# A change to a kernel

A Trainium2 kernel in raw Bass. Each change is traced through the code before it is run; then its result is given, and at the end why.

## The inputs

From the reference program:

~~~python
kernel_name = 'mk_gnn_resnorm_d4_gnn_r32_b15f36'
~~~

The reference program's inputs, by name, type and shape:

~~~text
x: float32 [3125, 128]
src: int32 [100000]
dst: int32 [100000]
edge_attr_3: float32 [100000, 3]
edge_attr_4: float32 [100000, 4]
edge_attr_8: float32 [100000, 8]
node_type_4: int32 [3125]
L0_gnn_eps: float32 []
L0_gnn_W1: float32 [128, 128]
L0_gnn_b1: float32 [128]
L0_gnn_W2: float32 [128, 128]
L0_gnn_b2: float32 [128]
L0_gnn_gamma: float32 [128]
L0_gnn_beta: float32 [128]
L1_gnn_W_up_s: float32 [32, 32]
L1_gnn_W_up_v: float32 [32, 32]
L1_gnn_W_r1: float32 [8, 8]
L1_gnn_W_r2: float32 [8, 128]
L1_gnn_W_dn_s: float32 [64, 64]
L1_gnn_W_dn_v: float32 [64, 32]
L1_gnn_W_sk_s: float32 [4, 32, 64]
L1_gnn_W_sk_v: float32 [4, 32, 32]
L2_gnn_Wq: float32 [128, 128]
L2_gnn_bq: float32 [128]
L2_gnn_Wk: float32 [128, 128]
L2_gnn_bk: float32 [128]
L2_gnn_Wv: float32 [128, 128]
L2_gnn_bv: float32 [128]
L2_gnn_gamma: float32 [128]
L2_gnn_beta: float32 [128]
L3_gnn_W1: float32 [128, 128]
L3_gnn_as1: float32 [128]
L3_gnn_ad1: float32 [128]
L3_gnn_We1: float32 [3, 128]
L3_gnn_ae1: float32 [128]
L3_gnn_b1: float32 [128]
L3_gnn_g1: float32 [128]
L3_gnn_be1: float32 [128]
L3_gnn_W2: float32 [128, 128]
L3_gnn_as2: float32 [128]
L3_gnn_ad2: float32 [128]
L3_gnn_We2: float32 [3, 128]
L3_gnn_ae2: float32 [128]
L3_gnn_b2: float32 [128]
L3_gnn_g2: float32 [128]
L3_gnn_be2: float32 [128]
L3_gnn_W3: float32 [128, 128]
L3_gnn_as3: float32 [128]
L3_gnn_ad3: float32 [128]
L3_gnn_We3: float32 [3, 128]
L3_gnn_ae3: float32 [128]
L3_gnn_b3: float32 [128]
L3_gnn_g3: float32 [128]
L3_gnn_be3: float32 [128]
~~~

## The kernel

This version passes the check below. Parts that the changes do not touch are left out, as marked.

~~~python
from contextlib import ExitStack
from itertools import count as numbers
import concourse.bass as bass
from concourse import mybir
F32 = mybir.dt.float32
I32 = mybir.dt.int32
ALU = mybir.AluOpType
ACT = mybir.ActivationFunctionType
AX = mybir.AxisListType
NODES = 3125
EDGES = 100000
D = 128
LANES = 125
BLOCKS = NODES // LANES
PER_LANE = EDGES // LANES
SLOTS = 128
GROUP = 4
PAIR = 2
GROUP_PAIRS = GROUP // PAIR
MOST_PAIRS = (EDGES + BLOCKS * (PAIR * SLOTS - 1)) // (PAIR * SLOTS)
GROUPS = -(-MOST_PAIRS // GROUP_PAIRS)
PAIRS = GROUPS * GROUP_PAIRS
TILES = PAIRS * PAIR
RECORD = 16
CHUNK = 8
# ... lines 26 to 29 left out
RADIAL = 8
FAR = -1e30
# ... lines 32 to 41 left out
RING = 4
DEEP = 8
CREDIT = DEEP
REGISTERS = numbers()
def made(k):
    return k + (CREDIT + 1)
def free(k, ring=RING):
    return k + (CREDIT + 1 - ring)
# ... lines 50 to 58 left out
def in_steps(engine, count, stages, ring=RING):
    lead = -(-max(max(lag for lag, _ in stages), ring) // ring) * ring
    def step(n):
        for lag, stage in stages:
            if 0 <= n - lag < count:
                stage(n - lag, (n - lag) % ring, (n - lag) // ring)
    for n in range(lead):
        step(n)
    first, last = CREDIT + 1 - ring - max(lag for lag, _ in stages), CREDIT + ring
    names = {c: engine.alloc_register(f"count{next(REGISTERS)}") for c in range(max(first, CREDIT + 1 - lead), last + 1)}
    with engine.Fori(lead // ring, count // ring) as i:
        for c, register in names.items():
            engine.reg_mov(register, i * ring + c)
        for turn in range(ring):
            for lag, stage in stages:
                q = turn - lag
                stage(Turn(i, ring, q, names), q % ring, i + q // ring)
    for register in names.values():
        engine.free_register(register)
    for n in range(count // ring * ring, count + lead):
        step(n)
# ... lines 80 to 90 left out
    def sbuf(self, name, shape, dtype=F32):
        return self.stack.enter_context(self.nc.sbuf_tensor(f"{self.name}_{name}", shape, dtype))
# ... lines 93 to 102 left out
def row_of(vector, partitions):
    return vector.rearrange("(a n) -> a n", a=1).to_broadcast([partitions, vector.shape[0]])
def constants(nc, m):
    with Phase(nc, "constants") as ph:
        step, whole = ph.sem("step"), ph.sem("whole")
        ramp = ph.sbuf("ramp", [128, PAIRS], I32)
# ... lines 109 to 111 left out
        def _(pool):
            chain = Chain(pool, step)
            chain(pool.memset(m.ones[:, :], 1.0))
            chain(pool.memset(m.ident[:, :], 0.0))
            chain(pool.affine_select(out=m.ident[:, :], in_=m.ident[:, :], compare_op=ALU.not_equal, fill=1.0,
# ... lines 117 to 119 left out
            chain(pool.iota(ramp[:, :], pattern=[[1, PAIRS]], base=0, channel_multiplier=0))
            chain(pool.tensor_copy(m.ramp[:, :], ramp[:, :]))
# ... lines 122 to 127 left out
def put_in_order(nc, m, name, key, row, place, pair_block, runs=False):
    with Phase(nc, name) as ph:
# ... lines 130 to 153 left out
        def _(dve):
            chain = Chain(dve, step)
            chain(dve.tensor_scalar(first_node[:, :], m.ramp[0:LANES, 0:BLOCKS], float(LANES), None, ALU.mult))
# ... lines 157 to 186 left out
            with dve.Fori(0, BLOCKS) as b:
                dve.wait_ge(step, b * 3 + before)
                dve.tensor_scalar(inside[:, :], blk[:, :], m.ramp[0:LANES, ds(b, 1)], None, ALU.is_equal)\
# ... lines 190 to 195 left out
                dve.copy_predicated(out=position[:, :], mask=inside[:, :].bitcast(I32), data=count[:, :])\
# ... lines 197 to 205 left out
            with dve.Fori(0, BLOCKS - 1) as b:
                dve.wait_ge(step, b + before)
                dve.scalar_tensor_tensor(pair_blk[:, :], m.ramp[:, 0:PAIRS], pair_end[:, ds(b, 1)], pair_blk[:, :],
# ... lines 209 to 228 left out
def scatter_records(nc, m, name, table, width, row, parts, clear):
    steps = PER_LANE // CHUNK
    with Phase(nc, name) as ph:
# ... lines 232 to 235 left out
        index = ph.sbuf("index", [LANES, 2, CHUNK], I32)
# ... lines 237 to 239 left out
        def _(dve):
            dve.memset(clear[:, :], 0.0).then_inc(cleared, 1)
            def fill(k, s, used):
# ... lines 243 to 245 left out
                for first, n, source in mine["dve"]:
                    last = dve.tensor_copy(record[:, s, :, first:first + n], source[:, ds(k * CHUNK, CHUNK), :])
                last.then_inc(by_dve, 1)
            in_steps(dve, steps, [(0, fill)], 2)
        @block.scalar
        def _(act):
            def fill(k, s, used):
# ... lines 253 to 255 left out
                act.copy(index[:, s, :], row[:, ds(k * CHUNK, CHUNK)])
                for first, n, source in mine["act"]:
                    last = act.copy(record[:, s, :, first:first + n], source[:, ds(k * CHUNK, CHUNK), :])
                last.then_inc(by_act, 1)
            in_steps(act, steps, [(0, fill)], 2)
        @block.gpsimd
        def _(pool):
            pool.wait_ge(zeros_out, 16)
            def scatter(k, s, used):
# ... lines 265 to 268 left out
                for c in range(CHUNK):
                    pool.indirect_dma_start(
                        out=table[:, :], out_offset=bass.IndirectOffsetOnAxis(ap=index[:, s, c:c + 1], axis=0),
                        in_=record[:, s, c, :], in_offset=None).then_inc(scattered[s], 16)
            in_steps(pool, steps, [(0, scatter)], 2)
# ... lines 274 to 282 left out
def one_hots(dve, m, onehot, place):
    return dve.tensor_tensor(
        onehot, m.ramp[:, 1:1 + LANES].unsqueeze(1).to_broadcast([SLOTS, GROUP, LANES]),
        place.to_broadcast([SLOTS, GROUP, LANES]), ALU.is_equal)
def gathers(pool, table, rows, index, gathered):
    for j in range(GROUP):
        pool.indirect_dma_start(out=rows[:, j, :], out_offset=None, in_=table,
                                in_offset=bass.IndirectOffsetOnAxis(ap=index[:, j:j + 1], axis=0))\
            .then_inc(gathered, 16)
def index_stage(act, m, index, source, gathered, ready):
    def stage(k, s, used):
        if not is_new(used):
            act.wait_ge(gathered[s], used * (16 * GROUP))
            act.nop(nofuse=True)
        act.copy(index[:, s, :], source[:, ds(k * GROUP, GROUP)]).then_inc(ready, 1)
    return stage
def gather_stage(pool, table, rows, index, gathered, index_ready, rows_used, ring=RING):
    def stage(k, s, used):
        pool.wait_ge(index_ready, made(k))
# ... lines 302 to 304 left out
        gathers(pool, table, rows[:, s], index[:, s], gathered[s])
# ... lines 306 to 312 left out
def add_stage(dve, m, blocks, width, sums_of_pair, summed, first_added, added):
    def stage(k, s, used):
        for p in range(GROUP_PAIRS):
            b = dve.value_load(blocks[0:1, ds(k * GROUP_PAIRS + p, 1)], min_val=0, max_val=BLOCKS - 1)
# ... lines 317 to 319 left out
            dve.wait_ge(*((added, free(k, 1)) if p == 0 else (first_added, made(k))))
            dve.tensor_tensor(m.acc[:, ds(b, 1), 0:width], m.acc[:, ds(b, 1), 0:width], sums_of_pair(s % 2, p),
                              ALU.add).then_inc(first_added if p == 0 else added, 1)
    return stage
def sum_pairs(pe, left, right, sums_of_pair, s):
    for j in range(GROUP):
        last = pe.matmul(sums_of_pair(s % 2, j // PAIR), left(j), right(j), start=j % PAIR == 0,
                         stop=j % PAIR == PAIR - 1)
    return last
def sum_neighbours(nc, m, table):
    with Phase(nc, "gin") as ph:
        gathered = software_dma_sems(nc, m, ph, RING)
        index_ready, onehot_ready, summed, first_added, added, cleared = (
            ph.sem(x) for x in ("index_ready", "onehot_ready", "summed", "first_added", "added", "cleared"))
        index = ph.sbuf("index", [SLOTS, RING, GROUP], I32)
        rows = ph.sbuf("rows", [SLOTS, RING, GROUP, D])
        onehot = ph.sbuf("onehot", [SLOTS, RING, GROUP, LANES])
        sums = ph.psum("sums", [128, 2, 512])
        block = ph.block()
        def sums_of_pair(s, p):
            return sums[0:LANES, s, p * D:(p + 1) * D]
        @block.scalar
        def _(act):
            act.sem_inc(index_ready, CREDIT)
            in_steps(act, GROUPS, [(0, index_stage(act, m, index, m.sender, gathered, index_ready))])
        @block.gpsimd
        def _(pool):
            in_steps(pool, GROUPS, [(0, gather_stage(pool, table, rows, index, gathered, index_ready, summed))])
        @block.tensor
        def _(pe):
            pe.sem_inc(summed, CREDIT)
            def sum_tiles(k, s, used):
                pe.wait_ge(gathered[s], used * (16 * GROUP) + 16 * GROUP)
                pe.wait_ge(onehot_ready, made(k))
                pe.wait_ge(added, free(k, 2))
                sum_pairs(pe, lambda j: onehot[:, s, j, :], lambda j: rows[:, s, j, :], sums_of_pair, s)\
                    .then_inc(summed, 1)
            in_steps(pe, GROUPS, [(0, sum_tiles)])
        @block.vector
        def _(dve):
            dve.memset(m.acc[:, :, 0:D], 0.0).then_inc(cleared, 1)
            dve.wait_ge(cleared, 1)
            for s in (onehot_ready, first_added, added):
                dve.sem_inc(s, CREDIT)
            in_steps(dve, GROUPS, [
                (0, match_stage(dve, m, onehot, m.record, onehot_ready, summed)),
                (1, add_stage(dve, m, m.receiver_block, D, sums_of_pair, summed, first_added, added)),
            ])
def per_node(vector):
    return vector.unsqueeze(2).to_broadcast([LANES, BLOCKS, D])
def per_column(row):
    return row.unsqueeze(1).to_broadcast([LANES, BLOCKS, D])
# ... lines 372 to 397 left out
def gin_nodes(nc, m, x, eps, w1, b1, w2, b2, gamma, beta):
    with Phase(nc, "gin_nodes") as ph:
# ... lines 400 to 422 left out
        def _(dve):
# ... lines 424 to 440 left out
            in_steps(dve, BLOCKS, [(0, copy_z), (1, add_out)], 2)
# ... lines 442 to 448 left out
        def _(pe):
# ... lines 450 to 452 left out
            def turn(b, s, used):
                pe.wait_ge(z_copied, made(b))
                pe.wait_ge(zt_ready, free(b, 2))
                pe.transpose(turned[:, s, 0:LANES], z[:, s, :], m.ident[0:LANES, 0:LANES]).then_inc(z_turned, 1)
# ... lines 457 to 464 left out
            in_steps(pe, BLOCKS, [(0, turn), (0, first), (0, second)], 2)
        @block.scalar
        def _(act):
# ... lines 468 to 478 left out
            in_steps(act, BLOCKS, [(0, copy_zt), (0, relu)], 2)
            norms.roots(act)
def projections(ph, name, src, weights, width, out_banks, evacuate, evacuator):
# ... lines 482 to 489 left out
    def dve(e, m):
# ... lines 491 to 502 left out
        in_steps(e, BLOCKS, [(0, copy)] + [(1, take)] * (evacuator == "dve"), 2)
        if evacuator == "dve":
            e.wait_ge(taken, made(BLOCKS - 1))
    def act(e, m):
# ... lines 507 to 517 left out
        in_steps(e, BLOCKS, [(0, copy_xt)] + [(1, take)] * (evacuator == "act"), 2)
    def pe(e, m):
        e.sem_inc(turned_done, CREDIT)
        e.sem_inc(multiplied, CREDIT)
        def turn(b, s, used):
            e.wait_ge(copied, made(b))
            e.wait_ge(xt_ready, free(b, 2))
            for c in range(chunks):
                last = e.transpose(turned[:, s, c * LANES:(c + 1) * LANES], x[:, s, c, :], m.ident[0:LANES, 0:LANES])
            last.then_inc(turned_done, 1)
        def multiply(b, s, used):
            e.wait_ge(xt_ready, made(b))
            e.wait_ge(taken, free(b, out_banks))
            for piece in range(pieces):
                low, high = 512 * piece, min(512 * piece + 512, width)
                for c in range(chunks):
                    last = e.matmul(outs[0:LANES, s % out_banks, piece, 0:high - low], xt[:, s, c, :],
                                    weights[c][:, low:high], start=c == 0, stop=c == chunks - 1)
            last.then_inc(multiplied, 1)
        in_steps(e, BLOCKS, [(0, turn), (0, multiply)], 2)
# ... lines 538 to 582 left out
def equivariant_sources(nc, m, table):
    with Phase(nc, "equivariant_sources") as ph:
# ... lines 585 to 589 left out
        def evacuate(b, s, outs):
            e = holder["dve"]
            e.tensor_scalar(up[:, ds(b, 1), :], outs[:, 0, 0:D], MUL ** -0.5, None, ALU.mult)
            for z in range(SPECIES):
# ... lines 594 to 596 left out
                for first, end, at in pieces:
                    values = outs[:, at // 512, at % 512:at % 512 + end - first]
                    target = m.skip[:, ds(b, 1), first:end]
                    if z == 0:
                        last = e.tensor_scalar(target, values, m.is_species[:, ds(b, 1), z], None, ALU.mult)
                    else:
                        last = e.scalar_tensor_tensor(target, values, m.is_species[:, ds(b, 1), z], target, ALU.mult,
                                                      ALU.add)
                if z < SPECIES - 1:
                    last.then_inc(part, 1)
                    e.wait_ge(part, b * (SPECIES - 1) + (z + 1))
                    e.nop(nofuse=True)
            return last
# ... lines 610 to 627 left out
def equivariant_messages(nc, m, table):
    with Phase(nc, "equivariant") as ph:
        gathered = software_dma_sems(nc, m, ph, RING)
        (index_ready, onehot_ready, record_ready, record_turned, turned_ready, hidden_summed, hidden_ready,
         weights_made, products, parts, messages_ready, summed, added, cleared) = (
            ph.sem(x) for x in ("index_ready", "onehot_ready", "record_ready", "record_turned", "turned_ready",
                                "hidden_summed", "hidden_ready", "weights_made", "products", "parts",
                                "messages_ready", "summed", "added", "cleared"))
        first_added = ph.sem("first_added")
        index = ph.sbuf("index", [SLOTS, RING, GROUP], I32)
        rows = ph.sbuf("rows", [SLOTS, RING, GROUP, D])
        onehot = ph.sbuf("onehot", [SLOTS, RING, GROUP, LANES])
        record = ph.sbuf("record", [SLOTS, RING, GROUP, RECORD])
# ... lines 641 to 649 left out
        sums = ph.psum("sums", [128, 2, GROUP_PAIRS, 2 * D])
        block = ph.block()
        def sums_of_pair(s, p):
            return sums[0:LANES, s, p, :]
        @block.scalar
        def _(act):
            for s in (index_ready, record_ready, turned_ready, hidden_ready):
# ... lines 657 to 665 left out
            def silu(k, s, used):
                act.wait_ge(hidden_summed, made(k))
                act.wait_ge(weights_made, free(k, 2))
                act.activation(hidden[:, s % 2, :], hidden_sum[0:GROUP * RADIAL, 0, 0:SLOTS], ACT.Silu,
                               scale=RADIAL ** -0.5).then_inc(hidden_ready, 1)
            in_steps(act, GROUPS, [(0, index_stage(act, m, index, m.sender, gathered, index_ready)),
                                   (1, copy_record), (1, copy_turned), (1, silu)])
        @block.gpsimd
        def _(pool):
            in_steps(pool, GROUPS, [(0, gather_stage(pool, table, rows, index, gathered, index_ready, products))])
        @block.tensor
        def _(pe):
            for s in (record_turned, hidden_summed, weights_made, summed):
                pe.sem_inc(s, CREDIT)
            def turn_record(k, s, used):
# ... lines 681 to 683 left out
                pe.transpose(radial[0:GROUP * RECORD, 0, 0:SLOTS], record[:, s, :, :].rearrange("p j w -> p (j w)"),
                             m.ident[:, :]).then_inc(record_turned, 1)
# ... lines 686 to 696 left out
            def sum_tiles(k, s, used):
                pe.wait_ge(messages_ready, made(k))
                pe.wait_ge(onehot_ready, made(k))
                pe.wait_ge(added, free(k, 2))
                sum_pairs(pe, lambda j: onehot[:, s, j, :], lambda j: message[:, s % 2, j, :], sums_of_pair, s)\
                    .then_inc(summed, 1)
            in_steps(pe, GROUPS, [(1, turn_record), (1, hide), (1, make_weights), (3, sum_tiles)])
        @block.vector
        def _(dve):
            dve.memset(m.acc[:, :, :], 0.0).then_inc(cleared, 1)
            dve.wait_ge(cleared, 1)
            for s in (onehot_ready, products, messages_ready, first_added, added):
                dve.sem_inc(s, CREDIT)
            def messages(k, s, used):
# ... lines 711 to 713 left out
                y = record[:, s, :, 5:8].unsqueeze(3).to_broadcast([SLOTS, GROUP, 3, MUL])
                w_ss, w_vs, w_vt, w_st = (weight[:, p, :, MUL * n:MUL * (n + 1)] for n in range(4))
                halves = message[:, p, :, 2 * MUL:].rearrange("p j (i h k) -> p j i h k", i=3, h=2)
                dve.wait_ge(gathered[s], used * (16 * GROUP) + 16 * GROUP)
# ... lines 718 to 733 left out
                dve.tensor_tensor(halves[:, :, :, 1, :], scalar_vt[:, p, :, :].unsqueeze(2).to_broadcast(
                    [SLOTS, GROUP, 3, MUL]), y, ALU.mult)
                dve.tensor_tensor(halves[:, :, :, 0, :], vectors, w_vs.unsqueeze(2).to_broadcast(
# ... lines 737 to 741 left out
            in_steps(dve, GROUPS, [
                (2, match_stage(dve, m, onehot, m.record, onehot_ready, summed)),
                (3, messages),
                (4, add_stage(dve, m, m.receiver_block, 2 * D, sums_of_pair, summed, first_added, added)),
# ... lines 746 to 785 left out
def attention_weights(nc, m, wq, bq, wk, bk, wv, bv):
    with Phase(nc, "attention_weights") as ph:
# ... lines 788 to 797 left out
        def _(pe):
            pe.wait_ge(loaded, 96)
            for n in range(3):
                last = pe.transpose(bank[:, n * D:(n + 1) * D], raw[:, n, :], m.ident[:, :])
            last.then_inc(turned, 1)
# ... lines 803 to 834 left out
def attention_messages(nc, m, table):
    wide = D + HEADS
    with Phase(nc, "attention") as ph:
        gathered = software_dma_sems(nc, m, ph, RING)
        (index_ready, onehot_ready, onehot_turned, turned_ready, queries_ready, parts, scores_ready, exp_ready,
         messages_ready, summed, added, cleared) = (
            ph.sem(x) for x in ("index_ready", "onehot_ready", "onehot_turned", "turned_ready", "queries_ready",
                                "parts", "scores_ready", "exp_ready", "messages_ready", "summed", "added", "cleared"))
        index = ph.sbuf("index", [SLOTS, RING, GROUP], I32)
        rows = ph.sbuf("rows", [SLOTS, RING, GROUP, 2 * D])
        onehot = ph.sbuf("onehot", [SLOTS, RING, GROUP, LANES])
        turned = ph.sbuf("turned", [LANES, RING, GROUP, SLOTS])
        product = ph.sbuf("product", [SLOTS, 2, GROUP, D])
        score = ph.sbuf("score", [SLOTS, 2, GROUP, HEADS])
        message = ph.sbuf("message", [SLOTS, RING, GROUP, wide])
        turned_bank = ph.psum("turned_bank", [128, GROUP, SLOTS])
        query_bank = ph.psum("query_bank", [128, 2, GROUP, D])
        sums = ph.psum("sums", [128, 2, 512])
        first_added = ph.sem("first_added")
        block = ph.block()
        def sums_of_pair(s, p):
            return sums[0:LANES, s, p * wide:(p + 1) * wide]
        @block.scalar
        def _(act):
            for s in (index_ready, turned_ready, exp_ready):
                act.sem_inc(s, CREDIT)
            def copy_turned(k, s, used):
                act.wait_ge(onehot_turned, made(k))
                act.wait_ge(queries_ready, free(k))
                act.copy(turned[:, s, :, :], turned_bank[0:LANES, :, :]).then_inc(turned_ready, 1)
            def exponentials(k, s, used):
# ... lines 866 to 868 left out
            in_steps(act, GROUPS, [(0, index_stage(act, m, index, m.receiver, gathered, index_ready)),
                                   (1, copy_turned), (2, exponentials)])
        @block.gpsimd
        def _(pool):
            in_steps(pool, GROUPS, [(0, gather_stage(pool, table, rows, index, gathered, index_ready,
                                                     messages_ready))])
        @block.tensor
        def _(pe):
            for s in (onehot_turned, queries_ready, summed):
                pe.sem_inc(s, CREDIT)
            def turn(k, s, used):
                pe.wait_ge(onehot_ready, made(k))
                pe.wait_ge(turned_ready, free(k, 1))
                for j in range(GROUP):
                    last = pe.transpose(turned_bank[0:LANES, j, :], onehot[:, s, j, :], m.ident[:, :])
                last.then_inc(onehot_turned, 1)
            def queries(k, s, used):
                for j in range(GROUP):
                    if j % PAIR == 0:
                        b = pe.value_load(m.sender_block[0:1, ds(k * GROUP_PAIRS + j // PAIR, 1)], min_val=0,
# ... lines 889 to 894 left out
                    last = pe.matmul(query_bank[:, s % 2, j, :], turned[:, s, j, :], m.query[:, ds(b, 1), :],
                                     start=True, stop=True)
                last.then_inc(queries_ready, 1)
            def sum_tiles(k, s, used):
                pe.wait_ge(messages_ready, made(k))
                pe.wait_ge(added, free(k, 2))
                sum_pairs(pe, lambda j: onehot[:, s, j, :], lambda j: message[:, s, j, :], sums_of_pair, s)\
                    .then_inc(summed, 1)
            in_steps(pe, GROUPS, [(1, turn), (1, queries), (3, sum_tiles)])
        @block.vector
        def _(dve):
            dve.memset(m.acc[:, :, 0:wide], 0.0).then_inc(cleared, 1)
            dve.wait_ge(cleared, 1)
            for s in (onehot_ready, scores_ready, messages_ready, first_added, added):
                dve.sem_inc(s, CREDIT)
            def scores(k, s, used):
                p = s % 2
                dve.wait_ge(gathered[s], used * (16 * GROUP) + 16 * GROUP)
# ... lines 913 to 928 left out
            def messages(k, s, used):
                dve.wait_ge(exp_ready, made(k))
                dve.nop(nofuse=True)
                dve.tensor_tensor(message[:, s, :, 0:D].rearrange("p j (h c) -> p j h c", h=HEADS),
                                  rows[:, s, :, D:2 * D].rearrange("p j (h c) -> p j h c", h=HEADS),
                                  message[:, s, :, D:wide].unsqueeze(3).to_broadcast([SLOTS, GROUP, HEADS, HEAD]),
                                  ALU.mult).then_inc(messages_ready, 1)
            in_steps(dve, GROUPS, [
                (1, match_stage(dve, m, onehot, m.sender_place, onehot_ready, summed)),
                (2, scores), (3, messages),
                (4, add_stage(dve, m, m.sender_block, wide, sums_of_pair, summed, first_added, added)),
            ])
def attention_nodes(nc, m, gamma, beta):
    with Phase(nc, "attention_nodes") as ph:
# ... lines 943 to 952 left out
        def _(dve):
# ... lines 954 to 957 left out
            for h in range(HEADS):
                at = slice(h * HEAD, (h + 1) * HEAD)
                chain(dve.tensor_tensor(r[:, :, at], m.acc[:, :, at],
                                        m.acc[:, :, D + h:D + h + 1].to_broadcast([LANES, BLOCKS, HEAD]), ALU.mult))
# ... lines 962 to 971 left out
WIDE = D + 2
def edge_logits(nc, m, layers):
    with Phase(nc, "edge_logits") as ph:
# ... lines 975 to 990 left out
        def _(dve):
# ... lines 992 to 995 left out
            for n in range(3):
                chain(dve.tensor_scalar(diagonal[:, n, :], m.ident[0:3, 0:3], factor[:, n:n + 1], None, ALU.mult))
# ... lines 998 to 1009 left out
            chain(dve.tensor_scalar(empty[:, :], m.record[:, :, 1], 0.0, FAR, ALU.is_equal, ALU.mult))
# ... lines 1011 to 1017 left out
            pe.matmul(bank[:, 0, 0:9], m.ones[0:3, :], diagonal[:, :, :].rearrange("p n a -> p (n a)"), start=True,
                      stop=True).then_inc(spread, 1)
            pe.wait_ge(asked, 2)
            pe.matmul(bank[0:LANES, 1, 0:3], m.ones[:, 0:LANES], total[:, :], start=True, stop=True)\
                .then_inc(spread, 1)
def gat_sources(nc, m, source, w, a_src, a_dst, table):
    with Phase(nc, f"gat{m.layer}_sources") as ph:
        stored, loaded, step, h_done = ph.sem("stored"), ph.sem("loaded"), ph.sem("step"), ph.sem("h_done")
        w_t = ph.sbuf("w", [D, D])
        a_src_t, a_dst_t = ph.sbuf("a_src", [LANES, D]), ph.sbuf("a_dst", [LANES, D])
        product = ph.sbuf("product", [LANES, BLOCKS, D])
        by_block = ph.sbuf("by_block", [BLOCKS, LANES])
        bank = ph.psum("bank", [128, 2, 512])
        al_d_ready, turned, copied, al_d_spread = (
            ph.sem(x) for x in ("al_d_ready", "turned", "copied", "al_d_spread"))
        block = ph.block()
        holder = {}
        def evacuate(b, s, outs):
            return holder["dve"].tensor_copy(m.h[:, ds(b, 1), 0:D], outs[:, 0, 0:D])
        dve_steps, act_steps, pe_steps = projections(ph, "h", source, [w_t], D, 2, evacuate, "dve")
        @block.vector
        def _(dve):
            holder["dve"] = dve
            chain = Chain(dve, step)
            dve_steps(dve, m)
            dve.wait_ge(loaded, 48)
            chain(dve.memset(m.h[:, :, D:D + 1], 1.0))
            chain(dve.memset(m.node_terms[:, 0:1, :], FAR))
            for a, target, done in ((a_src_t, m.h[:, :, D + 1], h_done), (a_dst_t, m.al_d[:, :], al_d_ready)):
                chain(dve.tensor_tensor(product[:, :, :], m.h[:, :, 0:D], per_column(a[:, :]), ALU.mult))
                chain(dve.tensor_reduce(target, product[:, :, :], AX.X, ALU.add))
                dve.sem_inc(done, 1)
            dve.wait_ge(turned, 1)
            chain(dve.tensor_copy(by_block[:, :], bank[0:BLOCKS, 0, 0:LANES]))
            dve.sem_inc(copied, 1)
            dve.wait_ge(al_d_spread, 1)
            chain(dve.tensor_copy(m.node_terms[:, 1:1 + PAIRS, 1], bank[0:LANES, 1, 0:PAIRS]))
        @block.scalar
        def _(act):
            act_steps(act, m)
        @block.tensor
        def _(pe):
            pe.wait_ge(loaded, 48)
            pe_steps(pe, m)
            pe.wait_ge(al_d_ready, 1)
            pe.transpose(bank[0:BLOCKS, 0, 0:LANES], m.al_d[:, :], m.ident[0:LANES, 0:LANES]).then_inc(turned, 1)
            pe.wait_ge(copied, 1)
            pe.matmul(bank[0:LANES, 1, 0:PAIRS], by_block[:, :], m.pair_is[:, :], start=True, stop=True)\
                .then_inc(al_d_spread, 1)
        @block.sync
        def _(sp):
            sp.dma_start(w_t[:, :], w).then_inc(loaded, 16)
            sp.dma_start(a_src_t[:, :], row_of(a_src, LANES)).then_inc(loaded, 16)
            sp.dma_start(a_dst_t[:, :], row_of(a_dst, LANES)).then_inc(loaded, 16)
            sp.wait_ge(h_done, 1)
            sp.dma_start(table.rearrange("(b p) f -> p b f", p=LANES), m.h[:, :, :]).then_inc(stored, 16)
            sp.wait_ge(stored, 16)
def gat_messages(nc, m, table):
    with Phase(nc, f"gat{m.layer}") as ph:
        gathered = software_dma_sems(nc, m, ph, DEEP)
        (index_ready, other_ready, other_turned, turned_ready, source_ready, masked_ready, masked_turned, found,
         with_al_d, found_alpha, top_ready, first_drop, drop_ready, scale_ready, terms_spread, edge_sum, edge_alpha,
         shift_ready, exp_ready, weighted_ready, summed, first_added, added, stored, cleared, tops_out) = (
            ph.sem(x) for x in (
                "index_ready", "other_ready", "other_turned", "turned_ready", "source_ready", "masked_ready",
                "masked_turned", "found", "with_al_d", "found_alpha", "top_ready", "first_drop", "drop_ready",
                "scale_ready", "terms_spread", "edge_sum", "edge_alpha", "shift_ready", "exp_ready",
# ... lines 1085 to 1091 stand in the diff
        source = ph.sbuf("source", [SLOTS, RING, GROUP])
        alpha = ph.sbuf("alpha", [SLOTS, 2, GROUP])
        weight = ph.sbuf("weight", [SLOTS, 2, GROUP])
        top = ph.sbuf("top", [LANES, 2, GROUP_PAIRS])
        drop = ph.sbuf("drop", [LANES, 2, GROUP_PAIRS])
        scale = ph.sbuf("scale", [LANES, RING, GROUP_PAIRS])
        run = ph.sbuf("run", [LANES, RING, GROUP_PAIRS, D + 1])
        turned_bank = ph.psum("turned_bank", [128, GROUP, SLOTS])
        masked_bank = ph.psum("masked_bank", [128, GROUP, SLOTS])
        terms_bank = ph.psum("terms_bank", [128, 2, 512])
        sums = ph.psum("sums", [128, 2, 512])
        block = ph.block()
        def sums_of_pair(s, p):
            return sums[0:LANES, s, p * (D + 1):(p + 1) * (D + 1)]
        def spread(s):
            return terms_bank[:, s, 0:2 * GROUP].rearrange("p (j t) -> p j t", t=2)
        @block.scalar
        def _(act):
            for s in (index_ready, turned_ready, scale_ready, exp_ready, stored):
                act.sem_inc(s, CREDIT)
            def turn_over(k, s, used):
                s = s % RING
                act.wait_ge(other_turned, made(k))
                act.wait_ge(terms_spread, free(k))
                act.activation(turned[:, s, :, :], turned_bank[0:LANES, :, :], ACT.Copy, bias=1.0, scale=-1.0)\
                    .then_inc(turned_ready, 1)
            def scales(k, s, used):
                act.wait_ge(drop_ready, made(k))
                act.wait_ge(added, free(k))
                act.activation(scale[:, s % RING, :], drop[:, s % 2, :], ACT.Exp).then_inc(scale_ready, 1)
            def exponentials(k, s, used):
                act.wait_ge(shift_ready, made(k))
                act.activation(weight[:, s % 2, :], weight[:, s % 2, :], ACT.Exp).then_inc(exp_ready, 1)
            def store(k, s, used):
                for p in range(GROUP_PAIRS):
                    b = act.value_load(m.receiver_block[0:1, ds(k * GROUP_PAIRS + p, 1)], min_val=0,
                                       max_val=BLOCKS - 1)
                    if p == 0:
                        act.wait_ge(added, made(k))
                        act.nop(nofuse=True)
                        act.wait_ge(stored, free(k, 1))
                        act.nop(nofuse=True)
                        act.copy(m.acc[:, ds(b, 1), 0:D + 1], run[:, s % RING, p, :]).then_inc(tops_out, 1)
                    else:
                        act.wait_ge(tops_out, k + 1)
# ... lines 1137 to 1144 stand in the diff
                act.copy(m.top[:, ds(b, 1)], m.node_terms[:, ds(end, 1), 0]).then_inc(tops_out, 1)
            act.wait_ge(tops_out, GROUPS + BLOCKS)
        @block.gpsimd
        def _(pool):
            in_steps(pool, GROUPS, [(0, gather_stage(pool, table, rows, index, gathered, index_ready, summed, DEEP))],
                     DEEP)
        @block.tensor
        def _(pe):
            for s in (other_turned, masked_turned, terms_spread, summed):
                pe.sem_inc(s, CREDIT)
            def turn(k, s, used):
# ... lines 1156 to 1162 stand in the diff
                pe.wait_ge(found, free(k, 1))
                for j in range(GROUP):
                    last = pe.transpose(masked_bank[0:LANES, j, :], masked[:, s % 2, j, :], m.ident[:, :])
                last.then_inc(masked_turned, 1)
            def spread_terms(k, s, used):
                pe.wait_ge(top_ready, made(k))
                pe.wait_ge(turned_ready, made(k))
                pe.wait_ge(shift_ready, free(k, 2))
                pe.nop(nofuse=True)
                for j in range(GROUP):
                    last = pe.matmul(spread(s % 2)[:, j, :], turned[:, s % RING, j, :],
                                     m.node_terms[:, ds(k * GROUP_PAIRS + (1 + j // PAIR), 1), :], start=True,
                                     stop=True)
                last.then_inc(terms_spread, 1)
            def sum_tiles(k, s, used):
                pe.wait_ge(weighted_ready, made(k))
# ... lines 1179 to 1185 stand in the diff
            dve.memset(run[:, RING - 1, GROUP_PAIRS - 1, :], 0.0).then_inc(cleared, 1)
            dve.memset(m.node_terms[:, 0:1, :], FAR).then_inc(cleared, 1)
            dve.wait_ge(cleared, 3)
            for s in (other_ready, source_ready, masked_ready, found, with_al_d, found_alpha, top_ready, first_drop,
                      drop_ready, edge_sum, edge_alpha, shift_ready, weighted_ready, first_added, added):
                dve.sem_inc(s, CREDIT)
            def wait(sem, value):
# ... lines 1193 to 1201 stand in the diff
                wait(gathered[s], used * (16 * GROUP) + 16 * GROUP)
                dve.tensor_tensor(source[:, s % RING, :], rows[:, s, :, D + 1],
# ... lines 1204 to 1212 stand in the diff
                wait(masked_turned, made(k))
                dve.tensor_reduce(top[:, s % 2, :], masked_bank[0:LANES, :, :].rearrange(
                    "p (q j) s -> p q (j s)", q=GROUP_PAIRS), AX.X, ALU.max).then_inc(found, 1)
            def add_al_d(k, s, used):
                wait(found, made(k))
                dve.tensor_tensor(top[:, s % 2, :], top[:, s % 2, :],
                                  m.node_terms[:, ds(k * GROUP_PAIRS + 1, GROUP_PAIRS), 1], ALU.add)\
                    .then_inc(with_al_d, 1)
            def rectify_found(k, s, used):
                wait(with_al_d, made(k))
                dve.scalar_tensor_tensor(top[:, s % 2, :], top[:, s % 2, :], 0.2, top[:, s % 2, :], ALU.mult,
                                         ALU.max).then_inc(found_alpha, 1)
            def run_top(k, s, used):
                wait(found_alpha, made(k))
                dve.tensor_tensor_scan(m.node_terms[:, ds(k * GROUP_PAIRS + 1, GROUP_PAIRS), 0],
                                       m.reset[0:LANES, ds(k * GROUP_PAIRS, GROUP_PAIRS)], top[:, s % 2, :],
                                       m.node_terms[:, ds(k * GROUP_PAIRS, 1), 0], ALU.add, ALU.max)\
                    .then_inc(top_ready, 1)
            def drops(k, s, used):
                wait(top_ready, made(k))
                wait(scale_ready, free(k, 2))
                for p in range(GROUP_PAIRS):
                    dve.scalar_tensor_tensor(drop[:, s % 2, p:p + 1], m.node_terms[:, ds(k * GROUP_PAIRS + p, 1), 0],
                                             m.reset[0:LANES, ds(k * GROUP_PAIRS + p, 1)],
                                             m.node_terms[:, ds(k * GROUP_PAIRS + (p + 1), 1), 0], ALU.add,
                                             ALU.subtract).then_inc(first_drop if p == 0 else drop_ready, 1)
            def edge_sums(k, s, used):
                wait(terms_spread, made(k))
                dve.tensor_tensor(alpha[:, s % 2, :], source[:, s % RING, :], spread(s % 2)[:, :, 1], ALU.add)\
                    .then_inc(edge_sum, 1)
            def edge_alphas(k, s, used):
                wait(edge_sum, made(k))
                dve.scalar_tensor_tensor(alpha[:, s % 2, :], alpha[:, s % 2, :], 0.2, alpha[:, s % 2, :], ALU.mult,
                                         ALU.max).then_inc(edge_alpha, 1)
            def shifts(k, s, used):
                wait(edge_alpha, made(k))
                dve.tensor_tensor(weight[:, s % 2, :], alpha[:, s % 2, :], spread(s % 2)[:, :, 0], ALU.subtract)\
                    .then_inc(shift_ready, 1)
# ... lines 1251 to 1272 stand in the diff
            ph.sem(n) for n in ("loaded", "step", "asked", "answered", "stored", "x_done"))
        totals_asked, totals_ready = ph.sem("totals_asked"), ph.sem("totals_ready")
        bias_t, gamma_t, beta_t = (ph.sbuf(n, [LANES, D]) for n in ("bias", "gamma", "beta"))
        own, peak, inverse = (ph.sbuf(n, [LANES, BLOCKS]) for n in ("own", "peak", "inverse"))
        drop = ph.sbuf("drop", [LANES, 2, BLOCKS])
        column = ph.sbuf("column", [LANES, D])
        mean, inv_std, std = (ph.sbuf(n, [LANES, D]) for n in ("mean", "inv_std", "std"))
        square = ph.sbuf("square", [LANES, BLOCKS, D])
        norms = Norms(ph, [1e-5]) if x_out is not None else None
        bank = ph.psum("bank", [128, 512])
        block = ph.block()
        @block.sync
        def _(sp):
            for tile, source in ((bias_t, bias), (gamma_t, gamma), (beta_t, beta)):
                sp.dma_start(tile[:, :], row_of(source, LANES)).then_inc(loaded, 16)
            if x_out is not None:
                sp.wait_ge(x_done, 1)
                sp.dma_start(x_out.rearrange("(b p) f -> p b f", p=LANES), m.x[:, :, :]).then_inc(stored, 16)
                sp.wait_ge(stored, 16)
        @block.vector
        def _(dve):
            chain = Chain(dve, step)
            t = target[:, :, 0:D]
            sums, exps, tops = m.acc[:, :, 0:D], m.acc[:, :, D], m.top[:, :]
            chain(dve.tensor_tensor(own[:, :], m.h[:, :, D + 1], m.al_d[:, :], ALU.add))
            chain(dve.tensor_scalar(own[:, :], own[:, :], m.mean_logit[:, m.layer:m.layer + 1], None, ALU.add))
            chain(dve.scalar_tensor_tensor(own[:, :], own[:, :], 0.2, own[:, :], ALU.mult, ALU.max))
            chain(dve.tensor_tensor(peak[:, :], own[:, :], tops, ALU.max))
            chain(dve.tensor_tensor(drop[:, 0, :], tops, peak[:, :], ALU.subtract))
            chain(dve.tensor_tensor(drop[:, 1, :], own[:, :], peak[:, :], ALU.subtract))
            dve.sem_inc(asked, 1)
            dve.wait_ge(answered, 1)
            chain(dve.tensor_tensor(exps, exps, drop[:, 0, :], ALU.mult))
            chain(dve.tensor_tensor(exps, exps, drop[:, 1, :], ALU.add))
            chain(dve.tensor_scalar(exps, exps, 1e-16, None, ALU.add))
            chain(dve.reciprocal(inverse[:, :], exps))
            chain(dve.tensor_tensor(drop[:, 0, :], drop[:, 0, :], inverse[:, :], ALU.mult))
            chain(dve.tensor_tensor(drop[:, 1, :], drop[:, 1, :], inverse[:, :], ALU.mult))
            chain(dve.tensor_tensor(sums, sums, per_node(drop[:, 0, :]), ALU.mult))
            chain(dve.tensor_tensor(square[:, :, :], m.h[:, :, 0:D], per_node(drop[:, 1, :]), ALU.mult))
            chain(dve.tensor_tensor(t, sums, square[:, :, :], ALU.add))
            dve.wait_ge(loaded, 48)
            chain(dve.tensor_tensor(t, t, per_column(bias_t[:, :]), ALU.add))
            chain(dve.scalar_tensor_tensor(t, t, 0.01, t, ALU.mult, ALU.max))
            chain(dve.tensor_reduce(column[:, :], t.rearrange("p b f -> p f b"), AX.X, ALU.add))
            dve.sem_inc(totals_asked, 1)
            dve.wait_ge(totals_ready, 1)
            chain(dve.tensor_scalar(mean[:, :], bank[0:LANES, 0:D], 1.0 / NODES, None, ALU.mult))
            chain(dve.tensor_tensor(t, t, per_column(mean[:, :]), ALU.subtract))
            chain(dve.tensor_tensor(square[:, :, :], t, t, ALU.mult))
            chain(dve.tensor_reduce(column[:, :], square[:, :, :].rearrange("p b f -> p f b"), AX.X, ALU.add))
            dve.sem_inc(totals_asked, 1)
            dve.wait_ge(totals_ready, 2)
            chain(dve.tensor_scalar(inv_std[:, :], bank[0:LANES, D:2 * D], 1.0 / NODES, 1e-5, ALU.mult, ALU.add))
            dve.sem_inc(asked, 1)
            dve.wait_ge(answered, 2)
            chain(dve.reciprocal(inv_std[:, :], std[:, :]))
            chain(dve.tensor_tensor(inv_std[:, :], inv_std[:, :], gamma_t[:, :], ALU.mult))
            chain(dve.tensor_tensor(t, t, per_column(inv_std[:, :]), ALU.mult))
            chain(dve.tensor_tensor(t, t, per_column(beta_t[:, :]), ALU.add))
            if x_out is not None:
                chain(dve.tensor_tensor(m.x[:, :, :], m.x[:, :, :], t, ALU.add))
                norms.normalize(dve, chain, m.x[:, :, :])
                dve.sem_inc(x_done, 1)
        @block.scalar
        def _(act):
# ... lines 1339 to 1352 left out
def gnn(nc, x, src, dst, edge_attr_3, edge_attr_4, edge_attr_8, node_type_4, *rest, stop=99, dump=None):
    *w, out = rest
    stack = ExitStack()
    with stack:
        m = Memory()
        m.kept = stack
        def sbuf(name, shape, dtype=F32):
            return stack.enter_context(nc.sbuf_tensor(name, shape, dtype))
        m.ident = sbuf("ident", [128, 128])
        m.ones = sbuf("ones", [128, 128])
        m.earlier = sbuf("earlier", [128, 128])
        m.ramp = sbuf("ramp", [128, PAIRS])
        m.lane = sbuf("lane", [128, 1])
        m.record = sbuf("records", [SLOTS, TILES, RECORD])
        m.sender = sbuf("sender", [SLOTS, TILES], I32)
# ... lines 1368 to 1393 left out
        with ExitStack() as layer:
            def own(name, shape, dtype=F32):
                return layer.enter_context(nc.sbuf_tensor(name, shape, dtype))
# ... lines 1397 to 1402 left out
            sources = nc.dram_tensor("equivariant_table", [NODES, D], F32, kind="Internal").ap()
            equivariant_weights(nc, m, *w[7:15], node_type_4)
            equivariant_sources(nc, m, sources)
            equivariant_messages(nc, m, sources)
# ... lines 1407 to 1409 left out
        with ExitStack() as layer:
            m.qkv = layer.enter_context(nc.sbuf_tensor("qkv", [D, 3 * D], F32))
            m.qkv_bias = layer.enter_context(nc.sbuf_tensor("qkv_bias", [LANES, 3 * D], F32))
            m.query = layer.enter_context(nc.sbuf_tensor("query", [LANES, BLOCKS, D], F32))
            sources = nc.dram_tensor("attention_table", [NODES, 2 * D], F32, kind="Internal").ap()
            attention_weights(nc, m, *w[15:21])
            attention_sources(nc, m, sources)
            attention_messages(nc, m, sources)
# ... lines 1418 to 1429 left out
        for m.layer, (wn, a_src, a_dst, _, _, bias, gamma, beta) in enumerate(gat):
            sources = nc.dram_tensor(f"gat_table{m.layer}", [NODES, WIDE], F32, kind="Internal").ap()
            gat_sources(nc, m, m.x if m.layer == 0 else gat_in, wn, a_src, a_dst, sources)
            gat_messages(nc, m, sources)
            gat_nodes(nc, m, gat_in, bias, gamma, beta, out if m.layer == 2 else None)
def edge_records(nc, m, ph, table, row, place, src, edge_attr_3, edge_attr_4, edge_attr_8):
# ... lines 1436 to 1452 left out
    scatter_records(nc, m, "scatter_by_receiver", table, RECORD, row, [
        (0, 1, src_f[:, :].unsqueeze(2)),
        (1, 1, place[:, :].unsqueeze(2)),
# ... lines 1456 to 1459 left out
    with Phase(nc, "sender_index") as last:
        copied = last.sem("copied")
        block = last.block()
        @block.vector
        def _(dve):
            dve.tensor_copy(m.sender[:, :], m.record[:, :, 0]).then_inc(copied, 1)
            dve.wait_ge(copied, 1)
def sender_records(nc, m, ph, table, row, place, dst):
# ... lines 1468 to 1480 left out
    scatter_records(nc, m, "scatter_by_sender", table, 2, row, [
        (0, 1, dst_f[:, :].unsqueeze(2)),
        (1, 1, place[:, :].unsqueeze(2)),
    ], m.sender_place[:, :, :].rearrange("p t w -> p (t w)"))
    with Phase(nc, "receiver_index") as last:
        copied = last.sem("copied")
        block = last.block()
# ... lines 1488 to 1505 left out
~~~

## The check

Each version is built for the chip and then run in the instruction-level simulator with its race detector on. The run must end, and the outputs must be finite and agree with the reference within bounds. A version can fail by a data race, a semaphore race, a deadlock, NaN or inf, wrong values, a read of memory that it has not written, or a refusal by the build. The simulator fills memory that was never written with NaN and refuses most reads of bytes that still belong to an earlier tile.

## Change 1, to the kernel above

~~~diff
--- before.py
+++ after.py
@@ -1085,7 +1085,7 @@
                 "weighted_ready", "summed", "first_added", "added", "stored", "cleared", "tops_out"))
         index = ph.sbuf("index", [SLOTS, DEEP, GROUP], I32)
         rows = ph.sbuf("rows", [SLOTS, DEEP, GROUP, WIDE])
-        other = ph.sbuf("other", [SLOTS, RING, GROUP, LANES])
+        other = ph.sbuf("other", [SLOTS, DEEP, GROUP, LANES])
         turned = ph.sbuf("turned", [LANES, RING, GROUP, SLOTS])
         masked = ph.sbuf("masked", [SLOTS, 2, GROUP, LANES])
         weighted = ph.sbuf("weighted", [SLOTS, 2, GROUP, LANES])
@@ -1137,8 +1137,8 @@
                         act.nop(nofuse=True)
                         act.copy(m.acc[:, ds(b, 1), 0:D + 1], run[:, s % RING, p, :]).then_inc(stored, 1)
             act.wait_ge(cleared, 3)
-            in_steps(act, GROUPS, [(3, exponentials), (0, index_stage(act, m, index, m.sender, gathered, index_ready)),
-                                   (0, turn_over), (2, scales), (5, store)], DEEP)
+            in_steps(act, GROUPS, [(0, index_stage(act, m, index, m.sender, gathered, index_ready)),
+                                   (0, turn_over), (6, store), (3, exponentials), (2, scales)], DEEP)
             act.wait_ge(top_ready, made(GROUPS - 1))
             with act.Fori(0, BLOCKS) as b:
                 end = act.value_load(m.pairs_end[0:1, ds(b, 1)], min_val=0, max_val=PAIRS)
@@ -1156,7 +1156,7 @@
                 pe.wait_ge(other_ready, made(k))
                 pe.wait_ge(turned_ready, free(k, 1))
                 for j in range(GROUP):
-                    last = pe.transpose(turned_bank[0:LANES, j, :], other[:, s % RING, j, :], m.ident[:, :])
+                    last = pe.transpose(turned_bank[0:LANES, j, :], other[:, s, j, :], m.ident[:, :])
                 last.then_inc(other_turned, 1)
             def turn_masked(k, s, used):
                 pe.wait_ge(masked_ready, made(k))
@@ -1179,7 +1179,7 @@
                 pe.wait_ge(added, free(k, 2))
                 sum_pairs(pe, lambda j: weighted[:, s % 2, j, :], lambda j: rows[:, s, j, 0:D + 1], sums_of_pair, s)\
                     .then_inc(summed, 1)
-            in_steps(pe, GROUPS, [(4, sum_tiles), (2, spread_terms), (1, turn_masked), (0, turn)], DEEP)
+            in_steps(pe, GROUPS, [(0, turn), (1, turn_masked), (4, sum_tiles), (2, spread_terms)], DEEP)
         @block.vector
         def _(dve):
             dve.memset(m.acc[:, :, 0:D + 1], 0.0).then_inc(cleared, 1)
@@ -1193,9 +1193,9 @@
                 dve.wait_ge(sem, value)
                 dve.nop(nofuse=True)
             def match(k, s, used):
-                wait(other_turned, free(k))
+                wait(other_turned, free(k, DEEP))
                 dve.tensor_tensor(
-                    other[:, s % RING, :, :], m.ramp[:, 1:1 + LANES].unsqueeze(1).to_broadcast([SLOTS, GROUP, LANES]),
+                    other[:, s, :, :], m.ramp[:, 1:1 + LANES].unsqueeze(1).to_broadcast([SLOTS, GROUP, LANES]),
                     m.record[:, ds(k * GROUP, GROUP), 1:2].to_broadcast([SLOTS, GROUP, LANES]), ALU.not_equal)\
                     .then_inc(other_ready, 1)
             def sources(k, s, used):
@@ -1204,9 +1204,8 @@
                                   m.edge_logit[:, m.layer, ds(k * GROUP, GROUP)], ALU.add).then_inc(source_ready, 1)
             def mask(k, s, used):
                 wait(source_ready, made(k))
-                wait(other_ready, made(k))
                 wait(masked_turned, free(k, 2))
-                dve.scalar_tensor_tensor(masked[:, s % 2, :, :], other[:, s % RING, :, :], FAR,
+                dve.scalar_tensor_tensor(masked[:, s % 2, :, :], other[:, s, :, :], FAR,
                                          source[:, s % RING, :].unsqueeze(2).to_broadcast([SLOTS, GROUP, LANES]),
                                          ALU.mult, ALU.add).then_inc(masked_ready, 1)
             def find(k, s, used):
@@ -1251,22 +1250,25 @@
             def weigh(k, s, used):
                 wait(exp_ready, made(k))
                 wait(summed, free(k, 2))
-                dve.scalar_tensor_tensor(weighted[:, s % 2, :, :], other[:, s % RING, :, :], 0.0,
+                dve.scalar_tensor_tensor(weighted[:, s % 2, :, :], other[:, s, :, :], 0.0,
                                          weight[:, s % 2, :].unsqueeze(2).to_broadcast([SLOTS, GROUP, LANES]),
                                          ALU.is_equal, ALU.mult).then_inc(weighted_ready, 1)
-            def accumulate(k, s, used):
-                s4 = s % RING
+            def add_first(k, s, used):
+                wait(added, free(k, 1))
                 wait(summed, made(k))
                 wait(scale_ready, made(k))
                 wait(stored, free(k))
-                for p in range(GROUP_PAIRS):
-                    wait(*((added, free(k, 1)) if p == 0 else (first_added, made(k))))
-                    old = run[:, (s4 - 1) % RING, GROUP_PAIRS - 1, :] if p == 0 else run[:, s4, p - 1, :]
-                    dve.scalar_tensor_tensor(run[:, s4, p, :], old, scale[:, s4, p:p + 1], sums_of_pair(s % 2, p),
-                                             ALU.mult, ALU.add).then_inc(first_added if p == 0 else added, 1)
+                dve.scalar_tensor_tensor(run[:, s % RING, 0, :], run[:, (s - 1) % RING, GROUP_PAIRS - 1, :],
+                                         scale[:, s % RING, 0:1], sums_of_pair(s % 2, 0), ALU.mult, ALU.add)\
+                    .then_inc(first_added, 1)
+            def add_second(k, s, used):
+                wait(first_added, made(k))
+                dve.scalar_tensor_tensor(run[:, s % RING, 1, :], run[:, s % RING, 0, :], scale[:, s % RING, 1:2],
+                                         sums_of_pair(s % 2, 1), ALU.mult, ALU.add).then_inc(added, 1)
             in_steps(dve, GROUPS, [
-                (2, find), (3, edge_sums), (2, add_al_d), (3, edge_alphas), (2, rectify_found), (3, shifts),
-                (2, run_top), (1, sources), (2, drops), (1, mask), (0, match), (3, weigh), (4, accumulate)], DEEP)
+                (1, sources), (2, find), (0, match), (2, add_al_d), (3, edge_sums), (1, mask), (2, rectify_found),
+                (3, edge_alphas), (4, weigh), (2, run_top), (3, shifts), (5, add_first), (2, drops),
+                (5, add_second)], DEEP)
 def gat_nodes(nc, m, target, bias, gamma, beta, x_out=None):
     with Phase(nc, f"gat{m.layer}_nodes") as ph:
         loaded, step, asked, answered, stored, x_done = (
~~~

### Trace

1. Hunks in order.
 - `other` in SBUF goes from `RING` (4) to `DEEP` (8) slots.
 - The ACT stage list is reordered, and `store` moves from lag 5 to 6.
 - `turn` reads `other[:, s]`, and the PE list is reordered.
 - `match` writes `other[:, s]` and waits `other_turned` at `free(k, DEEP)`.
 - `mask` reads `other[:, s]` and loses `wait(other_ready, made(k))`.
 - `weigh` reads `other[:, s]` and moves from lag 3 to 4.
 - `accumulate` (lag 4) splits into `add_first` and `add_second` (lag 5), and the DVE list is reordered.

2. Space. `other` grows from 4·4·125·4 = 8000 to 16000 bytes per partition. The phase's printed large tiles are then rows 16640, other 16000, turned 8192, masked 4000, weighted 4000 and run 4128, about 53 KB. Several persistent tiles are left out, so the total cannot be formed. PSUM is untouched: 1 + 1 + 2 + 2 banks.

3. Trip counts. `MOST_PAIRS` = 106375 // 256 = 415, so `GROUPS` = 208, or 26 turns of 8. The lead is 8 and the tail is steps 208 to 215; lags 5 and 6 finish at 212 and 213. `Turn` is left out. Does a lag of 5 or 6 need a count outside `names`, which here covers 1 to 17? `stored` at k+5 with q = −5 asks for 0, and `tops_out` at k+1 with q = −6 asks for −5. The old `store`, at lag 5, already asked for −4 with the same lower bound of 1, and the equivariant `add_stage` (ring 4, lag 4) asks for 4 where the bound is 5. Counts below the bound are therefore already served.

4. `other` reuse. `match(k)` writes slot k % 8 after `other_turned >= k+1`, which is the count for `turn(k-8)`. For k = 8 the wait is 9 = `made(0)`. The other readers of that slot are `mask(k-8)` at DVE step k−7 and `weigh(k-8)` at step k−4, both earlier on DVE than step k. Moreover `weigh(k-8)` released `sum_tiles(k-8)`, whose `summed` count `add_first(k-8)` awaited at step k−3. With four slots, `match(k+4)` would precede `weigh(k)` within one step; eight slots keep them apart.

5. The removed wait. Can `mask(k)` read `other[:, s]` before `match(k)` has written it? The Trainium skill's VectorE page warns that DRAIN does not make a same-engine read-after-write safe, so a wait or an explicit drain must order it. `match(k)` is issued at step k and `sources(k)` opens step k+1. `mask(k)` comes later in step k+1 and retains `wait(source_ready, made(k))`. For k = 0 the sequence is match(0), sources(0), match(1), then mask(0) waiting for 9, which only completion of sources(0) supplies.

6. That closure needs completion of a later DVE instruction to cover an earlier one. The PSUM page calls VectorE's queue strict FIFO, and engine-attached updates fire on completion. The kernel also depends on this: `drops` puts its p = 0 write on `first_drop`, while ACT's `scales` reads both columns after `drop_ready` alone. From k = 1 there is further cover: `find` and `add_al_d` put a `found` wait between the two. The wait is redundant, and the removal leaves no race.

7. Does `weigh(k)` have its inputs? It awaits `exp_ready`, which follows shifts(k), edge_sums(k), spread_terms(k), turn_over(k) and turn(k), and turn awaited `other_ready`. `weight` has two slots: shifts(k+2) at step k+5 follows weigh(k) at step k+4, and weigh(k) already awaited exp(k). `weighted` is guarded by `summed` at k+7, that is sum_tiles(k−2).

8. The split adds. `add_first(k)` awaits `added` at k+8 = `made(k-1)`, so run's previous last entry is complete. It also awaits `summed`, `scale_ready` and `stored` at k+5 = store(k−4). At k = 0 it reads `run[:, 3, 1, :]`, cleared by the memset and awaited through `cleared >= 3`; s = 4 also gives slot 3. `add_second` reads run[.,0] after `first_added`, and only it increments `added`, once per k. It keeps scale column 1 and the sum of pair 1. Each instruction has one PSUM input, and both SBUF tensors start at partition 0.

9. Other slots under the new lags. `source` is written at step k+1 and last read by edge_sums at k+3; its slot returns at k+5. `scale` is rewritten only after `added` of k−4. `alpha` and `top` live within one step each. `sums` bank k % 2 is rewritten after `added` of k−2. `terms_bank` is rewritten after `shift_ready` of k−2, `masked_bank` after `found` of k−1, and `turned_bank` after `turned_ready` of k−1. No PE write meets a DVE or ACT read of the same bank.

10. Deadlock, on a middle step n = 100. DVE runs sources 99, find 98, match 100, add_al_d 98, edge_sums 97, mask 99, rectify 98, edge_alphas 97, weigh 96, run_top 98, shifts 97, add_first 95, drops 98, add_second 95.
 - find 98 needs turn_masked 98 in PE step 99, which needs mask 98 and find 97, both in DVE step 99.
 - edge_sums 97 needs spread_terms 97, last in PE step 99; ahead of it sum_tiles 95 needs weigh 95 (DVE step 99), and it needs run_top 97 (step 99).
 - weigh 96 needs exp 96 in ACT step 99. Ahead of that, turn_over 99 needs turn 99 (match 99) and store 93 needs add_second 93 (DVE step 98).
 - add_first 95 needs sum_tiles 95 (PE 99), scales 95 (ACT 97) and store 91 (ACT 97).
 - drops 98 needs scales 96, ACT step 98, which needs drops 96.
 Every edge from DVE step 100 to PE or ACT goes to an earlier step.

11. The reverse direction in step 100. PE sum_tiles 96 needs weigh 96, then spread_terms 98 needs run_top 98. ACT exp 97 needs shifts 97, then scales 98 needs drops 98 and `added` of 94 (DVE step 99). None of those DVE items needs a PE or ACT item of step 100. Pool's gather 100 needs index 100 and, with `DEEP`, `summed` of 92, from PE step 96. The order is acyclic, tail included, since the tail only drops items.

12. Semaphore counts. `stored` and `added` still rise by one per group, from 9 to 217. `tops_out` rises once per `store`, and `k + 1` is awaited by ACT in its own order. No increment gains a second writer.

13. Forecast: the riskiest new access is mask's read of `other[:, s]` without `other_ready`. `wait(source_ready, made(k))` on a later DVE instruction closes it. What remains open is the unprinted space total and the unprinted `Turn`; nothing printed points to a failure.

Verdict before the run: it passes the check (chance of passing: 85 in 100).

### Result

The version passed the check.

## Why change 1 passed

A near version failed with a data race:

~~~text
RaceCondition: Single-core race (core 0)
READ(gat0_run) without proper synchronization with prior op WRITE(gat0_run) which is DVE instruction #8814, but this READ is only synchronized with DVE instructions through #8813.
[cut]
~~~

From that version to this one:

~~~diff
--- before.py
+++ after.py
@@ -1255,4 +1255,5 @@
                                          ALU.is_equal, ALU.mult).then_inc(weighted_ready, 1)
             def add_first(k, s, used):
+                wait(added, free(k, 1))
                 wait(summed, made(k))
                 wait(scale_ready, made(k))
~~~

The riskiest read is `run[:, (s - 1) % RING, GROUP_PAIRS - 1, :]` in `add_first`, which `add_second` of the previous group writes on the same engine. `wait(added, free(k, 1))` asks for k + 8 = `made(k-1)`, which that `add_second` supplies. The old `accumulate` had the same wait at p == 0.

The near version lacks this line. Its message names a READ of `gat0_run` after WRITE #8814, synchronized only through #8813. The remaining waits reach less far: `summed` implies `added` of k−2, `scale_ready` and `stored` only k−4.

On middle steps `add_al_d`'s wait on a later `find` would also cover the write, so the race likely falls in the drain. At step 211 only `weigh(207)`, not awaited, stands between `add_second(205)` and `add_first(206)`. At step 212 no other printed DVE stage stands between `add_second(206)` and `add_first(207)`. The message does not name the groups.

The deciding rule is in the VectorE page: DRAIN does not make a same-engine read-after-write safe. The message agrees. The removed `other_ready` wait differs: `mask(k)` still awaits `sources(k)`, a later instruction of the FIFO queue.

On a chip. No chip run of this version is shown, and a pass in the simulator leaves that open.

The trace in hindsight. Step 8 decided it: `added` at k+8 equals `made(k-1)`, "so run's previous last entry is complete". Step 13 ranked mask's read as riskiest, though the near run broke at `add_first`.

False numbers:
- Step 3, "`names`, which here covers 1 to 17": `last` = 8 + 8 = 16, so it covers 1 to 16.
- Step 12, "from 9 to 217": `CREDIT` is 8 and 208 increments follow, so 8 to 216.

Neither changes the finding. Step 3 rested on the left-out `Turn`, and the `summed` wait of step 11's gather is also left out. The pass settles the unsummed space, by the build, and, for the simulator, the counts below the bound. It also accepts the dropped `other_ready` wait.

To carry over. When a loop of dependent accumulations is split into stages, check that the first stage still waits for the previous group's last write, and test the drain steps too, where other stages' waits no longer cover it.
